# A change to a kernel

A Trainium2 kernel in raw Bass for eight cores. Each change is traced through the code before it is run; then its result is given, and at the end why.

## The inputs

The reference program's inputs, by name, type and shape, before any split over the cores:

~~~text
x: float32 [16, 256, 128]
ctx_1024: float32 [16, 64, 128]
mask_BxS2_bf0: bool [16, 64]
mask_BxS2_bk0: bool [16, 64]
g_xattn: float32 [2]
g_ffn: float32 [2]
L0_xattn_Wq: float32 [128, 128]
L0_xattn_bq: float32 [128]
L0_xattn_Wk: float32 [128, 128]
L0_xattn_bk: float32 [128]
L0_xattn_Wv: float32 [128, 128]
L0_xattn_bv: float32 [128]
L0_xattn_Wo: float32 [128, 128]
L0_xattn_bo: float32 [128]
L0_ffn_router_w: float32 [128, 4]
L0_ffn_router_b: float32 [4]
L0_ffn_w1: float32 [4, 128, 512]
L0_ffn_w3: float32 [4, 128, 512]
L0_ffn_w2: float32 [4, 512, 128]
L1_xattn_ln_x_w: float32 [128]
L1_xattn_ln_x_b: float32 [128]
L1_xattn_ln_l_w: float32 [128]
L1_xattn_ln_l_b: float32 [128]
L1_xattn_Wq: float32 [128, 512]
L1_xattn_Wkv: float32 [128, 1024]
L1_xattn_q_scale: float32 [64]
L1_xattn_k_scale: float32 [64]
L1_xattn_Wo: float32 [512, 128]
L1_xattn_ln_o_w: float32 [128]
L1_xattn_ln_o_b: float32 [128]
L1_ffn_Wg: float32 [8, 128]
L1_ffn_routing_bias: float32 [8]
L1_ffn_W1: float32 [8, 341, 128]
L1_ffn_W2: float32 [8, 341, 128]
L1_ffn_W3: float32 [8, 128, 341]
L1_ffn_Ws1: float32 [341, 128]
L1_ffn_Ws2: float32 [341, 128]
L1_ffn_Ws3: float32 [128, 341]
~~~

## The kernel

This version passes the check below. Parts that the changes do not touch are left out, as marked.

~~~python
from contextlib import ExitStack
import concourse.bass as bass
import numpy as np
from concourse import mybir
F32 = mybir.dt.float32
F32R = mybir.dt.float32r
I32 = mybir.dt.int32
U8 = mybir.dt.uint8
ACT = mybir.ActivationFunctionType
ALU = mybir.AluOpType
AX = mybir.AxisListType
P = 128
NCORES = 8
NB, NT, NCTX = 16 // NCORES, 256, 64
TOK, CTX = NB * NT, NB * NCTX
TILES = TOK // P
H0, C0 = 16, 8
H1, C1 = 8, 64
INNER = H1 * C1
KEYS = NT + NCTX
F0, F1 = 512, 341
E0, K0, E1, K1 = 4, 2, 8, 4
QPOS = NT - NCTX
NEG = -float(np.finfo(np.float32).max)
LN_EPS = 1e-5
MAGIC = 0x5F3759DF
COLS = ["bq", "bq_swap", "bk", "bk_swap", "bv", "ln_l_w", "ln_l_b", "ln_x_w", "ln_x_b", "q_scale", "k_scale"]
ROWS = {"bo": P, "bv": P, "router_b": E0, "routing_bias": E1, "ln_o_w": P, "ln_o_b": P, "g": 4}
# ... lines 29 to 32 left out
NROWS = _n
class Layer:
    def __init__(self, name, experts, hidden, routed, top, g):
# ... lines 36 to 40 left out
        self.order += [(e, f) for e in range(experts) for f in range(whole * P, hidden)]
        self.hidden = len(self.order)
        self.units = -(-self.hidden // P)
        self.width = [min(P, self.hidden - u * P) for u in range(self.units)]
        self.pattern, self.patterns = [], []
        for u in range(self.units):
            owners = [self.order[u * P + i][0] for i in range(self.width[u])]
            if self.shared and set(owners) == {0}:
                self.pattern.append(None)
# ... lines 50 to 52 left out
            self.pattern.append(self.patterns.index(owners))
        self.first_unit = [self.pattern.index(p) for p in range(len(self.patterns))]
        self.gated = [u for u in range(self.units) if self.pattern[u] is not None]
    def gated_through(self, u):
        return sum(v <= u for v in self.gated)
    def spreads_at(self, u):
        return [p for p, v in enumerate(self.first_unit) if max(v, GATES_IN + 1) == u]
    @property
    def cols(self):
        return 2 * self.hidden + self.units * P
    def at(self, u):
        return u * 3 * P
    def unit_cols(self, u):
        return 2 * self.width[u] + P
    def high_slot(self, u):
        return u + 1 if u < self.gated[0] else max(u + 1, GATES_IN + 2)
    def down_slot(self, u):
        return u + 3 if u < self.gated[0] else max(u + 3, GATES_IN + 3 + (u - self.gated[0] + 1) // 2)
H_BUFS, HS_BUFS = 6, 4
GATES_IN = 2
L0 = Layer("f0", E0, F0, E0, K0, 2)
L1 = Layer("f1", E1 + 1, F1, E1, K1, 3)
SEL_AT = {L0.name: 0, L1.name: len(L0.patterns) * P}
SEL_COLS = (len(L0.patterns) + len(L1.patterns)) * P
SEL_ROWS = 2 * L1.gates
WA_COLS = 3 * INNER
def pieces(cols, step):
    return [(at, min(step, cols - at)) for at in range(0, cols, step)]
def by_units(L, n):
    return [(L.at(u), sum(L.unit_cols(v) for v in range(u, min(u + n, L.units)))) for u in range(0, L.units, n)]
W0_UNITS, W1_UNITS = 2, 3
W0_PIECES, WA_PIECES, W1_PIECES = by_units(L0, W0_UNITS), pieces(WA_COLS, WA_COLS // 2), by_units(L1, W1_UNITS)
W1_IN_L0 = 8
def constants():
# ... lines 87 to 91 left out
    cos, sin = (np.tile(a, (1, H0)).T.astype(np.float32) for a in (cos, sin))
# ... lines 93 to 99 left out
    tri0, tri1 = (np.tile(np.tril(np.ones((n, n), np.float32), -1).reshape(1, n * n), (P, 1)) for n in (E0, E1))
    sel = np.zeros((SEL_ROWS, SEL_COLS), np.float32)
    for L in (L0, L1):
        for n, owners in enumerate(L.patterns):
            for i, e in enumerate(owners):
# ... lines 105 to 107 left out
CST = {"cos_k": (0, 64), "sin_k": (64, 128), "cos_q": (128, 192), "sin_q": (192, 256),
       "head_of": (256, 260), "vhalf": (260, 276), "barred": (276, 340), "tri0": (340, 356), "tri1": (356, 420)}
NCST = CST["tri1"][1]
def lay_out(a):
# ... lines 112 to 114 left out
    both = lambda v: np.tile(v, P // C1)
# ... lines 116 to 123 left out
    cat9 = lambda shared, w: np.concatenate([shared[None], w])
    def ffn(L, up, gate, down):
        e, h = (np.array(v) for v in zip(*L.order))
        rows = np.zeros((L.units * P, P), np.float32)
        rows[:L.hidden] = down[e, h]
        ups, gates = up[e, :, h].T, gate[e, :, h].T
        return f(*(part for u in range(L.units) for part in (
            ups[:, u * P:u * P + L.width[u]], gates[:, u * P:u * P + L.width[u]], rows[u * P:(u + 1) * P])))
    n1 = lambda n: cat9(a[f"L1_ffn_Ws{n}"], a[f"L1_ffn_W{n}"]).transpose(0, 2, 1)
    return {
# ... lines 134 to 143 left out
        "wo1": np.ascontiguousarray(a["L1_xattn_Wo"].reshape(4, P, P).transpose(1, 0, 2)),
        "w0": ffn(L0, a["L0_ffn_w1"], a["L0_ffn_w3"], a["L0_ffn_w2"]),
        "wa": f(a["L1_xattn_Wq"], a["L1_xattn_Wkv"]),
        "w1": ffn(L1, n1(1), n1(2), n1(3)),
    }
def build(nc, ins, out):
    ctx = ExitStack()
    ds = bass.ds
    with ctx:
        def sb(name, shape, dt=F32, scope=ctx):
            return scope.enter_context(nc.sbuf_tensor(name, shape, dt))
        def sem(name):
            return ctx.enter_context(nc.semaphore(name))
# ... lines 157 to 160 left out
        rows = sb("rows", [P, NROWS])
        cols = sb("cols", [P, len(COLS)])
        rw = sb("rw", [P, E0 + E1])
        rw_r = sb("rw_r", [P, 2 * (E0 + E1)], F32R)
# ... lines 165 to 173 left out
        def split_weights(name, n, scope):
            raw_scope = ExitStack()
            raw = sb(f"{name}_raw", [P, n], scope=raw_scope)
            raw_scope.close()
            return raw, sb(f"{name}_lo", [P, n], F32R, scope=scope), sb(f"{name}_hi", [P, n], F32R, scope=scope)
        wa_raw, wa_lo, wa_hi = split_weights("wa", WA_COLS, ctx)
        w1_raw, w1_lo, w1_hi = split_weights("w1", L1.cols, ctx)
        scope_b = ExitStack()
        xs_hi, xs_lo = (sb(n, [P, TOK], F32R, scope=scope_b) for n in ("xs_hi", "xs_lo"))
        act_t = sb("act_t", [P, 2, TOK], scope=scope_b)
        h32 = sb("h32", [P, H_BUFS, TOK], scope=scope_b)
        h_hi, h_lo = (sb(n, [P, HS_BUFS, TOK], F32R, scope=scope_b) for n in ("h_hi", "h_lo"))
        acc = sb("acc", [P, TOK], scope=scope_b)
        lg, lgd, gex = (sb(n, [P, TILES, E1], scope=scope_b) for n in ("lg", "lgd", "gex"))
        ghot = sb("ghot", [P, TILES, L1.gates], scope=scope_b)
        gred = sb("gred", [P, 3, TILES], scope=scope_b)
        cmp_gt, cmp_eq = (sb(n, [P, TILES, E1 * E1], scope=scope_b) for n in ("cmp_gt", "cmp_eq"))
        g2 = sb("g2", [P, TILES, 2 * L1.gates], F32R, scope=scope_b)
        gT = sb("gT", [2 * L1.gates, TOK], F32R, scope=scope_b)
        w0_raw, w0_lo, w0_hi = split_weights("w0", L0.cols, scope_b)
        scope_b.close()
        scope_a = ExitStack()
# ... lines 196 to 236 left out
        bank = [ctx.enter_context(nc.psum_tensor(f"bank{i}", [P, 512], F32)) for i in range(8)]
        def C(name):
            a, b = CST[name]
            return cst[:, a:b]
        def col(name):
            k = COLS.index(name)
            return cols[:, k:k + 1]
        def row(name):
            a, b = ROW_AT[name]
            return rows[:, a:b]
        def wide(ap, n):
            return ap.unsqueeze(1).to_broadcast([P, n, ap.shape[1]])
        ctx_loaded, xq_loaded, xr_loaded, small_loaded, late_loaded, sel_loaded, stored = (sem(n) for n in (
            "ctx_loaded", "xq_loaded", "xr_loaded", "small_loaded", "late_loaded", "sel_loaded", "stored"))
        w0_loaded = [sem(f"w0_loaded_{i}") for i in range(len(W0_PIECES))]
        wa_loaded = [sem(f"wa_loaded_{i}") for i in range(len(WA_PIECES))]
        w1_loaded = [sem(f"w1_loaded_{i}") for i in range(len(W1_PIECES))]
        w0_hi_made, wa_hi_made, w1_hi_made = sem("w0_hi_made"), sem("wa_hi_made"), sem("w1_hi_made")
        w0_lo_made, wa_lo_made, w1_lo_made = (sem(n) for n in ("w0_lo_made", "wa_lo_made", "w1_lo_made"))
# ... lines 256 to 271 left out
        class FfnSems:
            def __init__(self, L):
                self.rows, self.turned, self.x_hi, self.x_lo, self.logits, self.shifted, self.gate_exp, self.gates, \
                    self.gates_turned, self.gT, self.up, self.silu, self.h, self.gated, self.hi, self.lo, self.down, \
                    self.spread, self.y_read, self.y_turned, self.x = (sem(f"{L.name}_{n}") for n in (
                        "rows", "turned", "x_hi", "x_lo", "logits", "shifted", "gate_exp", "gates", "gates_turned",
                        "gT", "up", "silu", "h", "gated", "hi", "lo", "down", "spread", "y_read",
                        "y_turned", "x"))
        S_OF = {L0.name: FfnSems(L0), L1.name: FfnSems(L1)}
        A_BANKS, B_BANKS, Y_BANK, X_BANK = (0, 1), (2, 3, 6), 4, 7
        G_BANKS = (5, X_BANK)
        START = [("p", "q", 0), ("p", "q", 1), ("p", "k", 0), ("p", "k", 1), ("tq", 0, 0), ("tq", 0, 2),
                 ("p", "v", 0), ("p", "v", 1), ("p", "k", 2), ("p", "k", 3), ("tc", 0, 0), ("tk", 0, 0), ("tk", 0, 2)]
        RAMP = [("p", "q", 2), ("p", "q", 3)]
        BESIDE_SLOT = {0: ([], [("tq", 1, 0), ("tq", 1, 2)]),
                       1: ([("p", "v", 2), ("p", "v", 3)], [("tk", 1, 0), ("tk", 1, 2)]),
                       4: ([], [("o", 0, 0)])}
        END = [("o", 1, 0)]
        WORK = START + RAMP + [w for both in BESIDE_SLOT.values() for part in both for w in part] + END
        QK_TILES = [w for w in WORK if w[0] == "p" and w[1] != "v"]
        V_TILES = [w for w in WORK if w[0] == "p" and w[1] == "v"]
        TQ, TK = [w for w in WORK if w[0] == "tq"], [w for w in WORK if w[0] in ("tc", "tk")]
        TURNS = [w for w in WORK if w[0] in ("tq", "tc", "tk")]
        PROJECTED = [w for w in WORK if w[0] == "p"]
        def read_of(w):
            if w[0] == "p":
                return (c_v, V_TILES.index(w) + 1) if w[1] == "v" else (c_sq, QK_TILES.index(w) + 1)
            if w[0] == "o":
                return c_yd, w[1] + 1
            return (c_tq, TQ.index(w) + 1) if w[0] == "tq" else (c_tk, TK.index(w) + 1)
        def bank_of(w):
            return bank[5 + WORK.index(w) % 2]
        def sum_at(kind, t):
            return 1 + 4 * (t // 2) + 2 * (kind == "k") + t % 2
        SLOTS = NB * 4
        AHEAD = 2
        PT_BANKS = (2, 3, 7)
        MIDDLE_BY_ACT = SLOTS - 2
        def beside(m):
            return BESIDE_SLOT.get(m, ([], []))
        block = ctx.enter_context(nc.Block())
        @block.sync
        def _(sp):
            rows_x = ins["x"].rearrange("(b t p) d -> p t b d", p=P, t=2)
            tiles_x = x[:, :, :].rearrange("p (b t) d -> p t b d", t=2)
            sp.dma_start(tiles_x[:, 1], rows_x[:, 1]).then_inc(xq_loaded, 16)
            sp.dma_start(ctxr[:, :], ins["ctx"]).then_inc(ctx_loaded, 16)
            for dst, name in ((ctxT[:, :], "ctxT"), (eye[:, :], "eye"), (wA[:, :, :], "wA"), (cols[:, :], "cols"),
                              (rows[:, :], "rows"), (cst[:, :], "cst"), (pad[:, :], "pad")):
                sp.dma_start(dst, ins[name]).then_inc(small_loaded, 16)
            sp.dma_start(tiles_x[:, 0], rows_x[:, 0]).then_inc(xr_loaded, 16)
            for n, (at, width) in enumerate(W0_PIECES):
                sp.dma_start(w0_raw[:, at:at + width], ins["w0"][:, at:at + width]).then_inc(w0_loaded[n], 16)
            for dst, name in ((kmask[:, :, :], "kmask"), (rw[:, :], "rw"), (wo1[:, :, :], "wo1")):
                sp.dma_start(dst, ins[name]).then_inc(late_loaded, 16)
            for n, (at, width) in enumerate(WA_PIECES):
                sp.dma_start(wa_raw[:, at:at + width], ins["wa"][:, at:at + width]).then_inc(wa_loaded[n], 16)
            for n, (at, width) in enumerate(W1_PIECES):
                sp.dma_start(w1_raw[:, at:at + width], ins["w1"][:, at:at + width]).then_inc(w1_loaded[n], 16)
            rows_out = out.rearrange("(t p) d -> p t d", p=P)
            for b in range(NB):
                sp.wait_ge(S_OF[L1.name].x, b + 1)
                sp.dma_start(rows_out[:, 2 * b:2 * b + 2, :], x[:, 2 * b:2 * b + 2, :]).then_inc(stored, 16)
            sp.wait_ge(stored, 16 * NB)
        SMALL, LATE = 7 * 16, 3 * 16
        @block.gpsimd
        def _(pool):
            def lo_part(raw, hi, lo, at, width):
                return pool.tensor_tensor(lo[:, at:at + width], raw[:, at:at + width],
                                          hi[:, at:at + width].bitcast(F32), ALU.subtract)
            def w1_lo_part(u):
                pool.wait_ge(w1_hi_made, u + 1)
                lo_part(w1_raw, w1_hi, w1_lo, L1.at(u), L1.unit_cols(u)).then_inc(w1_lo_made, 1)
            def h_low(L, u):
                S, w = S_OF[L.name], L.width[u]
                if u >= HS_BUFS:
                    pool.wait_ge(S.down, u - HS_BUFS + 1)
                pool.wait_ge(S.hi, u + 1)
                pool.tensor_tensor(h_lo[0:w, u % HS_BUFS, :], h32[0:w, u % H_BUFS, :],
                                   h_hi[0:w, u % HS_BUFS, :].bitcast(F32), ALU.subtract).then_inc(S.lo, 1)
            def p_normed(m, t):
                pool.wait_ge(c_rd, 2 * m + t + 1)
                for it in (2 * t, 2 * t + 1):
                    p = sc[:, m % 3, it, :]
                    ins_ = pool.tensor_tensor(p, p, smalls[m % 3][:, 3, it:it + 1].to_broadcast([P, KEYS]), ALU.mult)
                ins_.then_inc(c_pn, 1)
            pool.dma_start(sel[:, :], ins["sel"]).then_inc(sel_loaded, 16)
            for n, piece in enumerate(W0_PIECES):
                pool.wait_ge(w0_hi_made, n + 1)
                lo_part(w0_raw, w0_hi, w0_lo, *piece).then_inc(w0_lo_made, 1)
            for n, piece in enumerate(WA_PIECES):
                pool.wait_ge(wa_hi_made, n + 1)
                lo_part(wa_raw, wa_hi, wa_lo, *piece).then_inc(wa_lo_made, 1)
            for u in range(L0.units):
                h_low(L0, u)
                if u % 2:
                    w1_lo_part(u // 2)
            rest = list(range(W1_IN_L0, L1.units))
            pool.wait_ge(c_rq, 1)
            keys = kc32[:, :].rearrange("p (h c) -> p h c", h=H1)
            pool.tensor_tensor(keys, keys, rqb[:, 1, 0:H1].unsqueeze(2).to_broadcast([P, H1, C1]), ALU.mult)\
                .then_inc(c_kcn, 1)
            for m in range(SLOTS):
                for t in range(2):
                    p_normed(m, t)
                for n in rest[m::SLOTS]:
                    w1_lo_part(n)
            for u in range(L1.units):
                h_low(L1, u)
        @block.tensor
        def _(pe):
            def keep_clock_up(n):
                for _ in range(n):
                    pe.matmul(bank[0][:, :], eye[:, :], wo1[:, :, :].rearrange("p a b -> p (a b)"), start=True, stop=True)
            def pass_a():
                pe.wait_ge(small_loaded, SMALL)
                pe.matmul(bank[1][:, 0:CTX], wA[:, 2, :], ctxT[:, :], start=True, stop=True)
                pe.matmul(bank[1][:, CTX:2 * CTX], wA[:, 3, :], ctxT[:, :], start=True, stop=True).then_inc(a_k, 1)
                pe.wait_ge(a_ctxdup, 1)
                for b in range(NB):
                    mm = pe.matmul(bank[2][:, b * P:(b + 1) * P], ctxdup[:, b, :, :].rearrange("p a b -> p (a b)"),
                                   wA[:, 4, :], start=True, stop=True)
                mm.then_inc(a_vp, 1)
                pe.wait_ge(a_xq, 1)
                for b in range(NB):
                    mm = pe.transpose(bank[0][:, b * P:(b + 1) * P], xn[:, 2 * b + 1, :], eye[:, :])
                mm.then_inc(a_t, 1)
                pe.wait_ge(a_xqT, 1)
                qin = xqT[:, :, :].rearrange("p a b -> p (a b)")
                pe.matmul(bank[0][:, 256:384], wA[:, 0, :], qin, start=True, stop=True)
                pe.matmul(bank[0][:, 384:512], wA[:, 1, :], qin, start=True, stop=True).then_inc(a_qp, 1)
                pe.wait_ge(a_kdone, 1)
                pe.matmul(bank[5][:, 0:NB], wA[:, 4, :], mctx[:, :], start=True, stop=True).then_inc(a_k, 1)
                pe.wait_ge(c_cn, 1)
                pe.transpose(bank[6][:, 0:CTX], ctxr[:, :], eye[:, :]).then_inc(c_ct, 1)
                pe.wait_ge(a_q, 1)
                for g in range(4):
                    for b in range(NB):
                        mm = pe.matmul(bank[1 + g][64 * b:64 * b + 64, 0:256], qT[32 * g:32 * g + 32, b, :],
                                       kbd[32 * g:32 * g + 32, b, :, :].rearrange("p a b -> p (a b)"),
                                       start=True, stop=True)
                    mm.then_inc(a_s, 1)
                pe.wait_ge(a_om, 1)
                for b in range(NB):
                    mm = pe.matmul(bank[0][:, b * P:(b + 1) * P], om_rows[:, b, :], wA[:, 5, :], start=True, stop=True)
                mm.then_inc(a_early, 1)
                for g in range(4):
                    pe.wait_ge(a_exp, g + 1)
                    if g == 0:
                        pe.wait_ge(c_c32, 1)
                        pe.wait_ge(a_om, 1)
                    for h in (2 * g, 2 * g + 1):
                        mm = pe.transpose(bank[5 + h // 4][:, (h % 4) * P:(h % 4 + 1) * P],
                                          pr[:, 2 * h:2 * h + 2, :].rearrange("p a b -> p (a b)"), eye[:, :])
                    if g % 2:
                        mm.then_inc(a_pt, 1)
                pe.wait_ge(a_kb, 1)
                for h in range(8):
                    if h % 4 == 0:
                        pe.wait_ge(a_pT, h // 4 + 1)
                    for b in range(NB):
                        mm = pe.matmul(bank[7][64 * b:64 * b + 64, 16 * h:16 * h + 16], pT[:, h, 64 * b:64 * b + 64],
                                       vbd[:, b, h, :], start=True, stop=True)
                mm.then_inc(a_pv, 1)
                pe.wait_ge(a_on, 1)
                pe.transpose(bank[7][:, P:2 * P], on[:, :], eye[:, :]).then_inc(a_ot, 1)
                pe.wait_ge(a_oT, 1)
                for b in range(NB):
                    mm = pe.matmul(bank[5][:, b * P:(b + 1) * P], oT[:, b, :], wA[:, 5, :], start=True, stop=True)
                mm.then_inc(a_y, 1)
            def c_context():
                pe.wait_ge(wa_lo_made, len(WA_PIECES))
                for to, w0 in ((bank[1], INNER), (bank[2], 2 * INNER)):
                    for q, (xt, wt) in enumerate(((ctx_hi, wa_hi), (ctx_hi, wa_lo), (ctx_lo, wa_hi))):
                        mm = pe.matmul(to[:, :], xt[:, :], wt[:, w0:w0 + INNER], start=(q == 0), stop=(q == 2))
                    mm.then_inc(c_kvc, 1)
            def ffn(L, w_hi, w_lo, split_done):
                S, G = S_OF[L.name], L.gates
                def logits():
                    pe.wait_ge(S.x_lo, 1)
                    r0 = 0 if L is L0 else 2 * E0
                    for t in range(TILES):
                        o, part = t * 2 * L.E, slice(t * P, (t + 1) * P)
                        pe.matmul(bank[X_BANK][:, o:o + 2 * L.E], xs_hi[:, part], rw_r[:, r0:r0 + 2 * L.E],
                                  start=True, stop=False, skip_group_check=True)
                        mm = pe.matmul(bank[X_BANK][:, o:o + L.E], xs_lo[:, part], rw_r[:, r0:r0 + L.E],
                                       start=False, stop=True, skip_group_check=True)
                    mm.then_inc(S.logits, 1)
                def up(u):
                    w = L.width[u]
                    if u >= len(A_BANKS):
                        pe.wait_ge(S.silu, u - len(A_BANKS) + 1)
                    if u >= len(B_BANKS):
                        pe.wait_ge(S.h, u - len(B_BANKS) + 1)
                    split_done(u)
                    a, b = (bank[A_BANKS[u % 2]], L.at(u)), (bank[B_BANKS[u % 3]], L.at(u) + w)
# ... lines 468 to 475 left out
                    mm.then_inc(S.up, 1)
                def down(u):
                    w, at = L.width[u], L.at(u) + 2 * L.width[u]
                    pe.wait_ge(S.hi, u + 1)
                    for q, (wt, ht) in enumerate(((w_hi, h_hi), (w_lo, h_hi), (w_hi, h_lo))):
                        if q == 2:
                            pe.wait_ge(S.lo, u + 1)
                        mm = pe.matmul(bank[Y_BANK][:, :], wt[0:w, at:at + P], ht[0:w, u % HS_BUFS, :],
                                       start=(u == 0 and q == 0), stop=(u == L.units - 1 and q == 2))
                    mm.then_inc(S.down, 1)
                pe.wait_ge(S.rows, 1)
                for t in range(TILES):
                    mm = pe.transpose(bank[X_BANK][:, t * P:(t + 1) * P], xn[:, t, :], eye[:, :])
                mm.then_inc(S.turned, 1)
                pe.wait_ge(S.x_hi, 1)
                for u in range(L.units):
                    up(u)
                    if u == GATES_IN:
# ... lines 494 to 497 left out
                        mm.then_inc(S.gates_turned, 1)
                    for v in range(L.units):
                        if L.down_slot(v) == u:
                            down(v)
                    for p in L.spreads_at(u):
                        pe.wait_ge(S.gT, 1)
                        if p >= len(G_BANKS):
                            last = max(v for v in L.gated if L.pattern[v] == p - len(G_BANKS))
                            pe.wait_ge(S.gated, L.gated_through(last))
                        at = SEL_AT[L.name] + p * P
                        pe.matmul(bank[G_BANKS[p % 2]][:, :], sel[0:2 * G, at:at + P], gT[0:2 * G, :], start=True,
                                  stop=True).then_inc(S.spread, 1)
                for v in range(L.units):
                    if L.down_slot(v) >= L.units:
                        down(v)
                pe.wait_ge(S.y_read, 1)
                for t in range(TILES):
                    mm = pe.transpose(bank[X_BANK][:, t * P:(t + 1) * P], acc[:, t * P:(t + 1) * P], eye[:, :])
                mm.then_inc(S.y_turned, 1)
            def c_work(w):
# ... lines 518 to 520 left out
                if w[0] == "p":
                    _, kind, t = w
                    w0 = {"q": 0, "k": INNER, "v": 2 * INNER}[kind]
                    hi, lo = kv_hi[:, t * P:(t + 1) * P], kv_lo[:, t * P:(t + 1) * P]
                    for q, (xt, wt) in enumerate(((hi, wa_hi), (hi, wa_lo), (lo, wa_hi))):
                        if n == 0 and q == 2:
                            pe.wait_ge(c_lo, 1)
# ... lines 528 to 554 left out
            def c_scores(m, t):
                b, g = divmod(m, 4)
                pe.wait_ge(c_tq, TQ.index(("tq", b, g // 2 * 2)) + 1)
                pe.wait_ge(c_tk, TK.index(("tk", b, g // 2 * 2)) + 1)
                if m + t > 0:
                    pe.wait_ge(c_sm, 4 * m + 2 * t)
                for half in range(2):
                    part = slice(64 * half, 64 * half + 64)
                    pe.matmul(bank[half][:, 0:KEYS], qcT[part, b, g, t * P:(t + 1) * P], kcT[part, b, g, :],
                              start=True, stop=True).then_inc(c_s, 1)
# ... lines 565 to 593 left out
            def pass_c():
# ... lines 595 to 604 left out
                for t in range(2):
                    c_work(RAMP[t])
                    c_scores(1, t)
                for m in range(SLOTS):
                    first, second = beside(m)
                    for w in first:
                        c_work(w)
                    if m + AHEAD < SLOTS:
                        c_scores(m + AHEAD, 0)
                    for kt in range(3):
                        c_turn_p(m, kt)
                    for w in second:
                        c_work(w)
                    if m + AHEAD < SLOTS:
                        c_scores(m + AHEAD, 1)
                    c_values(m)
# ... lines 621 to 626 left out
            pe.wait_ge(sel_loaded, 16)
            ffn(L0, w0_hi, w0_lo, lambda u: pe.wait_ge(w0_lo_made, u // W0_UNITS + 1))
            c_context()
            keep_clock_up(3)
            pass_c()
            pe.wait_ge(c_yd, NB)
            keep_clock_up(4)
            ffn(L1, w1_hi, w1_lo, lambda u: pe.wait_ge(w1_lo_made, u + 1))
        @block.scalar
        def _(act):
            def hi_part(raw, hi, at, width):
                return act.copy(hi[:, at:at + width], raw[:, at:at + width])
            def w0_hi_part(n):
                act.wait_ge(w0_loaded[n], 16)
                hi_part(w0_raw, w0_hi, *W0_PIECES[n]).then_inc(w0_hi_made, 1)
            def w1_hi_part(u):
                act.wait_ge(w1_loaded[u // W1_UNITS], 16)
                hi_part(w1_raw, w1_hi, L1.at(u), L1.unit_cols(u)).then_inc(w1_hi_made, 1)
            def pass_a():
                act.wait_ge(small_loaded, SMALL)
# ... lines 647 to 657 left out
                act.copy(ctx_hi[:, :], ctx32[:, :]).then_inc(c_chi, 1)
                for n in range(len(W0_PIECES) - 1):
                    w0_hi_part(n)
                for g in range(4):
                    part = slice(4 * g, 4 * g + 4)
                    act.wait_ge(a_sm, g + 1)
                    act.activation(pr[:, part, :], sm[:, part, :], ACT.Exp).then_inc(a_exp, 1)
                w0_hi_part(len(W0_PIECES) - 1)
                for k in range(2):
                    act.wait_ge(a_pt, k + 1)
# ... lines 668 to 677 left out
            def c_context_in():
                act.wait_ge(c_kvc, 1)
                act.copy(kc32[:, :], bank[1][:, :])
                act.activation(sq[:, 1, :], bank[1][:, :], ACT.Square).then_inc(c_csq, 1)
                act.wait_ge(c_kvc, 2)
                act.copy(vc32[:, :], bank[2][:, :]).then_inc(c_vc, 1)
            def ffn(L):
                S, E, G = S_OF[L.name], L.E, L.gates
                def silu(u):
                    w = L.width[u]
                    act.wait_ge(S.up, u + 1)
                    if u >= 2:
                        act.wait_ge(S.h, u - 1)
                    act.activation(act_t[0:w, u % 2, :], bank[A_BANKS[u % 2]][0:w, :], ACT.Silu).then_inc(S.silu, 1)
                def h_high(u):
                    w = L.width[u]
                    act.wait_ge(S.h, u + 1)
                    if L.pattern[u] is not None:
                        act.wait_ge(S.gated, L.gated_through(u))
                    if u >= HS_BUFS:
                        act.wait_ge(S.down, u - HS_BUFS + 1)
                    act.copy(h_hi[0:w, u % HS_BUFS, :], h32[0:w, u % H_BUFS, :]).then_inc(S.hi, 1)
                act.wait_ge(S.turned, 1)
                act.copy(xs_hi[:, :], bank[X_BANK][:, :]).then_inc(S.x_hi, 1)
                act.wait_ge(S.shifted, 1)
                act.activation(gex[:, :, 0:E], lgd[:, :, 0:E], ACT.Exp).then_inc(S.gate_exp, 1)
                for u in range(L.units):
                    silu(u)
                    if u == GATES_IN:
                        act.wait_ge(S.gates_turned, 1)
                        act.copy(gT[0:2 * G, :], bank[X_BANK][0:2 * G, :]).then_inc(S.gT, 1)
                    for v in range(L.units):
                        if L.high_slot(v) == u:
                            h_high(v)
                    if L is L0:
                        for v in (2 * u - 2, 2 * u - 1):
                            if 0 <= v < L1.units:
                                w1_hi_part(v)
                for v in range(L.units):
                    if L.high_slot(v) >= L.units:
                        h_high(v)
                if L is L0:
                    act.activation(warm[:, :], tg[:, 0:1], ACT.Exp)
                act.wait_ge(S.down, L.units)
                act.copy(acc[:, :], bank[Y_BANK][:, :]).then_inc(S.y_read, 1)
            def c_inputs():
                act.wait_ge(c_t, 1)
                for to, done in ((kv_hi, c_hi), (lat32, c_lat32)):
                    act.activation(to[:, :], bank[7][:, :], ACT.Identity, scale=col("ln_l_w"),
                                   bias=col("ln_l_b")).then_inc(done, 1)
# ... lines 728 to 756 left out
            def c_exps(m, t):
                b, g = divmod(m, 4)
                small = smalls[m % 3]
                act.wait_ge(c_nb, 2 * m + t + 1)
                for it in (2 * t, 2 * t + 1):
                    s_ = sc[:, m % 3, it, :]
                    at = (1 + 4 * b + t) * H1 + 2 * g + it % 2
                    ins_ = act.activation(s_, s_, ACT.Exp, scale=rqb[:, 1, at:at + 1], bias=small[:, 1, it:it + 1],
                                          accum_out=small[:, 2, it:it + 1])
                ins_.then_inc(c_exp, 1)
            def c_p_in(m):
                b = m // 4
                if m >= 2:
                    act.wait_ge(c_pv, m - 1)
                act.wait_ge(c_pt, 3 * m + 1)
                act.copy(pcT[:, m % 2, 0, :], bank[PT_BANKS[0]][:, :]).then_inc(c_p0, 1)
                if m >= MIDDLE_BY_ACT:
                    act.wait_ge(c_pt, 3 * m + 2)
                    act.copy(pcT[:, m % 2, 1, :], bank[PT_BANKS[1]][:, :]).then_inc(c_p1, 1)
                act.wait_ge(c_pt, 3 * m + 3)
                part = slice(NCTX * b, NCTX * (b + 1))
                act.copy(pcT[part, m % 2, 2, :], bank[PT_BANKS[2]][part, :]).then_inc(c_p2, 1)
            def c_o_in(m):
                b, g = divmod(m, 4)
                act.wait_ge(c_pv, m + 1)
                act.copy(ocT[:, b, g, :], bank[4][:, 0:NT]).then_inc(c_o, 1)
            def pass_c():
# ... lines 784 to 790 left out
                for t in range(2):
                    c_work(RAMP[t])
                    c_exps(1, t)
                for m in range(SLOTS):
                    first, second = beside(m)
                    for w in first:
                        c_work(w)
                    c_p_in(m)
                    if m + AHEAD < SLOTS:
                        c_exps(m + AHEAD, 0)
                    for w in second:
                        c_work(w)
                    if m + AHEAD < SLOTS:
                        c_exps(m + AHEAD, 1)
                    c_o_in(m)
            pass_a()
            ffn(L0)
            pass_c()
            ffn(L1)
        @block.vector
        def _(dve):
            done = [0]
            def link(ins_):
                done[0] += 1
                ins_.then_inc(own, 1)
                dve.wait_ge(own, done[0])
# ... lines 817 to 832 left out
            def tile(t):
                return x[:, t, :]
            def row_stats(tiles):
                for t in tiles:
                    ins_ = dve.bn_stats(stat[:, t, :], tile(t))
                link(ins_)
                for t in tiles:
                    ins_ = dve.bn_aggr(mv[:, t, :], stat[:, t, :])
                link(ins_)
            def rows_in(tiles, mul=1.0, add=LN_EPS):
                some = range(TILES)[tiles]
                r = rsqrt(mv[:, tiles, 1], len(some), mul, add)
                for i, t in enumerate(some):
                    ins_ = dve.tensor_scalar(xn[:, t, :], tile(t), mv[:, t, 0:1], r[:, i:i + 1], ALU.subtract, ALU.mult)
                return ins_
            def a_add(product, t):
                xs = x[:, :, :].rearrange("p (b t) d -> p t b d", t=2)[:, t]
                link(dve.tensor_tensor(ytmp[:, :, :], product.rearrange("p (b d) -> p b d", b=NB), wide(row("bo"), NB),
                                       ALU.add))
                return dve.scalar_tensor_tensor(out=xs, in0=ytmp[:, :, :], scalar=tg[:, 0:1], in1=xs,
                                                op0=ALU.mult, op1=ALU.add)
            def pass_a():
# ... lines 855 to 863 left out
                for b in range(NB):
                    t = 2 * b + 1
                    ins_ = dve.tensor_scalar(xn[:, t, :], tile(t), mv[:, t, 0:1], r[:, t - 1:t], ALU.subtract, ALU.mult)
                ins_.then_inc(a_xq, 1)
                dve.tensor_scalar(ctxr[:, :], ctxr[:, :], mv[:, 2, 0:1], r[:, 1:2], ALU.subtract, ALU.mult)\
                   .then_inc(c_cn, 1)
                dve.wait_ge(small_loaded, SMALL)
# ... lines 871 to 900 left out
                for g in range(4):
# ... lines 902 to 906 left out
                    dve.tensor_tensor(sm[:, part, :], sm[:, part, :],
                                      sred[:, 0, part].unsqueeze(2).to_broadcast([P, 4, NCTX]), ALU.subtract)\
                       .then_inc(a_sm, 1)
                dve.wait_ge(gate_ready, 1)
# ... lines 911 to 917 left out
                dve.wait_ge(c_chi, 1)
                dve.tensor_tensor(ctx_lo[:, :], ctx32[:, :], ctx_hi[:, :].bitcast(F32), ALU.subtract).then_inc(c_clo, 1)
                dve.wait_ge(a_pv, 1)
                dve.tensor_tensor(on[:, :].rearrange("p (h c) -> p h c", h=H0),
# ... lines 922 to 927 left out
                for r0, c0, n in ((0, 0, E0), (2 * E0, E0, E1)):
                    ins_ = dve.tensor_tensor(rw_r[:, r0 + n:r0 + 2 * n], rw[:, c0:c0 + n],
                                             rw_r[:, r0:r0 + n].bitcast(F32), ALU.subtract)
                ins_.then_inc(rw_ready, 1)
                rows_in(slice(0, TILES, 2))
                dve.wait_ge(a_y, 1)
                link(a_add(bank[5][:, 0:256], 1))
                row_stats((1, 3))
            def ffn(L):
                S, E, G, sh = S_OF[L.name], L.E, L.gates, L.shared
                hot = ghot[:, :, sh:sh + E]
                def route():
                    dve.wait_ge(S.logits, 1)
                    two = bank[X_BANK][:, 0:2 * TILES * E].rearrange("p (t e) -> p t e", t=TILES)
                    l, d = lg[:, :, 0:E], lgd[:, :, 0:E]
                    bias, tri = ("router_b", "tri0") if L is L0 else ("routing_bias", "tri1")
                    link(dve.tensor_tensor(l, two[:, :, E:2 * E], wide(row(bias), TILES), ALU.add))
                    link(dve.tensor_tensor(l, two[:, :, 0:E], l, ALU.add))
                    link(dve.tensor_reduce(gred[:, 0, :], l, AX.X, ALU.max))
                    dve.tensor_tensor(d, l, gred[:, 0, :].unsqueeze(2).to_broadcast([P, TILES, E]), ALU.subtract)\
                       .then_inc(S.shifted, 1)
                    flat_gt, flat_eq = cmp_gt[:, :, 0:E * E], cmp_eq[:, :, 0:E * E]
                    gt, eq = (a.rearrange("p t (a b) -> p t a b", a=E) for a in (flat_gt, flat_eq))
                    other = l.unsqueeze(2).to_broadcast([P, TILES, E, E])
                    mine = l.unsqueeze(3).to_broadcast([P, TILES, E, E])
                    dve.tensor_tensor(gt, other, mine, ALU.is_gt)
                    link(dve.tensor_tensor(eq, other, mine, ALU.is_equal))
                    link(dve.tensor_tensor(flat_eq, flat_eq, wide(C(tri), TILES), ALU.mult))
                    link(dve.tensor_tensor(gt, gt, eq, ALU.add))
                    link(dve.tensor_reduce(hot, gt, AX.X, ALU.add))
                    link(dve.tensor_scalar(hot, hot, float(L.K), None, ALU.is_lt))
                    dve.wait_ge(S.gate_exp, 1)
                    link(dve.tensor_tensor(hot, hot, gex[:, :, 0:E], ALU.mult))
                    link(dve.tensor_reduce(gred[:, 1, :], hot, AX.X, ALU.add))
                    link(dve.reciprocal(gred[:, 2, :], gred[:, 1, :]))
                    link(dve.tensor_scalar(gred[:, 2, :], gred[:, 2, :], tg[:, L.g:L.g + 1], None, ALU.mult))
                    if sh:
                        dve.tensor_copy(ghot[:, :, 0:1], tg[:, L.g:L.g + 1].unsqueeze(1).to_broadcast([P, TILES, 1]))
                    link(dve.tensor_tensor(hot, hot, gred[:, 2, :].unsqueeze(2).to_broadcast([P, TILES, E]), ALU.mult))
                    link(dve.tensor_copy(g2[:, :, 0:G], ghot[:, :, 0:G]))
                    dve.tensor_tensor(g2[:, :, G:2 * G], ghot[:, :, 0:G], g2[:, :, 0:G].bitcast(F32), ALU.subtract)\
                       .then_inc(S.gates, 1)
                def hidden(u):
                    w = L.width[u]
                    a, b = act_t[0:w, u % 2, :], bank[B_BANKS[u % 3]][0:w, :]
                    dve.wait_ge(S.silu, u + 1)
                    if u >= H_BUFS:
                        dve.wait_ge(S.lo, u - H_BUFS + 1)
                    h = h32[0:w, u % H_BUFS, :]
                    if L.pattern[u] is None:
                        ins_ = dve.scalar_tensor_tensor(out=h, in0=a, scalar=tg[0:w, L.g:L.g + 1], in1=b,
                                                        op0=ALU.mult, op1=ALU.mult)
                    else:
                        ins_ = dve.tensor_tensor(h, a, b, ALU.mult)
                    ins_.then_inc(S.h, 1)
                def gate(u):
                    w, p = L.width[u], L.pattern[u]
                    if p is None:
                        return
                    h = h32[0:w, u % H_BUFS, :]
                    dve.wait_ge(S.spread, p + 1)
                    dve.wait_ge(S.h, u + 1)
                    dve.tensor_tensor(h, h, bank[G_BANKS[p % 2]][0:w, :], ALU.mult).then_inc(S.gated, 1)
                rows_in(slice(1, TILES, 2) if L is L0 else slice(2, TILES)).then_inc(S.rows, 1)
                dve.wait_ge(S.x_hi, 1)
                dve.tensor_tensor(xs_lo[:, :], bank[X_BANK][:, :], xs_hi[:, :].bitcast(F32), ALU.subtract)\
                   .then_inc(S.x_lo, 1)
                route()
                for u in range(L.units):
                    hidden(u)
                    for v in range(L.units):
                        if max(v, GATES_IN + 1) == u:
                            gate(v)
                dve.wait_ge(S.y_turned, 1)
                for b in range(NB):
                    xs = x[:, 2 * b:2 * b + 2, :]
                    y = bank[X_BANK][:, b * NT:(b + 1) * NT].rearrange("p (t d) -> p t d", t=2)
                    dve.tensor_tensor(xs, y, xs, ALU.add).then_inc(S.x, 1)
            def c_setup_all():
                for b in range(NB):
                    dve.memset(key_row[:, b, 0:NT], 0.0)
                    dve.tensor_scalar(key_row[:, b, NT:KEYS], kmask[:, b, :], 1.0, -NEG / 2, ALU.subtract, ALU.mult)
                for k, name in enumerate(("ln_o_w", "ln_o_b")):
                    dve.tensor_scalar(lno[:, k, :], row(name), tg[:, 1:2], None, ALU.mult)
                link(dve.tensor_scalar(qks[:, :], col("q_scale"), col("k_scale"), float(C1 ** 0.5), ALU.mult, ALU.mult))
                dve.engine_nop().then_inc(c_setup, 1)
            def c_sum(n, source):
                dve.tensor_reduce(ss[:, n, :], source.rearrange("p (h c) -> p h c", h=H1), AX.X, ALU.add)\
                   .then_inc(c_ss, 1)
            def c_work(w):
                if w[0] == "p" and w[1] != "v":
                    n = QK_TILES.index(w)
                    dve.wait_ge(c_sq, n + 1)
                    c_sum(sum_at(w[1], w[2]), sq[:, n % 2, :])
            def scaled(keys, n):
                inv = rqb[:, 1, n * H1:(n + 1) * H1].unsqueeze(2).to_broadcast([P, H1, C1])
                k3 = keys.rearrange("p (h c) -> p h c", h=H1)
                return dve.tensor_tensor(k3, k3, inv, ALU.mult)
            def c_norms(b):
                n0, n1 = (0, 5) if b == 0 else (5, 9)
                dve.wait_ge(c_ss, 5 if b == 0 else 9)
                rsqrt(ss[:, n0:n1, :].rearrange("p j h -> p (j h)"), (n1 - n0) * H1, least=1e-24, buf=rqb, at=n0 * H1)
                dve.engine_nop().then_inc(c_rq, 1)
                dve.wait_ge(c_qk, QK_TILES.index(("p", "k", 2 * b + 1)) + 1)
                for t in (2 * b, 2 * b + 1):
                    ins_ = scaled(k32[:, t, :], sum_at("k", t))
                ins_.then_inc(c_kn, 1)
            def c_masked(m, t):
                b, g = divmod(m, 4)
                small = smalls[m % 3]
                if m >= 3:
                    dve.wait_ge(c_pt, 3 * (m - 2))
                for half in range(2):
                    it = 2 * t + half
                    dve.wait_ge(c_s, 4 * m + it + 1)
                    dve.tensor_tensor_reduce(sc[:, m % 3, it, :], bank[half][:, 0:KEYS], key_row[:, b, :], 1.0, NEG,
                                             ALU.add, ALU.max, small[:, 0, it:it + 1]).then_inc(c_sm, 1)
                dve.wait_ge(c_sm, 4 * m + 2 * t + 2)
                r = rqb[:, 1, :].rearrange("p (j h) -> p j h", h=H1)[:, 1 + 4 * b + t, 2 * g:2 * g + 2]
                dve.scalar_tensor_tensor(out=small[:, 1, 2 * t:2 * t + 2], in0=small[:, 0, 2 * t:2 * t + 2],
                                         scalar=-1.0, in1=r, op0=ALU.mult, op1=ALU.mult).then_inc(c_nb, 1)
            def c_reciprocals(m, t):
                small = smalls[m % 3]
                part = slice(2 * t, 2 * t + 2)
                dve.wait_ge(c_exp, 2 * m + t + 1)
                dve.reciprocal(small[:, 3, part], small[:, 2, part]).then_inc(c_rd, 1)
            def c_p_in(m):
                if m >= 2:
                    dve.wait_ge(c_pv, m - 1)
                dve.wait_ge(c_pt, 3 * m + 2)
                dve.tensor_copy(pcT[:, m % 2, 1, :], bank[PT_BANKS[1]][:, :]).then_inc(c_p1, 1)
            def c_y_stats(b):
                y = bank_of(("o", b, 0))
                xs = x[:, 2 * b:2 * b + 2, :]
# ... lines 1062 to 1069 left out
                for t in range(2):
                    ins_ = dve.scalar_tensor_tensor(out=yn[:, t, :], in0=y[:, t * P:(t + 1) * P],
                                                    scalar=c_mv[:, t, 0:1], in1=lno[:, 0, :],
                                                    op0=ALU.subtract, op1=ALU.mult)
                ins_.then_inc(c_yd, 1)
            def c_add(b):
                r = rsqrt(c_mv[:, :, 1], 2)
                dve.wait_ge(c_yd, b + 1)
                for t in range(2):
                    ins_ = dve.scalar_tensor_tensor(out=tile(2 * b + t), in0=yn[:, t, :], scalar=r[:, t:t + 1],
                                                    in1=tile(2 * b + t), op0=ALU.mult, op1=ALU.add)
                link(ins_)
                row_stats((2 * b, 2 * b + 1))
            def pass_c():
                dve.wait_ge(S_OF[L0.name].x, NB)
                row_stats(range(TILES))
                rows_in(slice(0, TILES), 1.0 + LN_EPS, LN_EPS * LN_EPS).then_inc(c_xn, 1)
# ... lines 1087 to 1089 left out
                dve.wait_ge(c_lat32, 1)
                dve.tensor_tensor(kv_lo[:, :], lat32[:, :], kv_hi[:, :].bitcast(F32), ALU.subtract).then_inc(c_lo, 1)
                for w in START[:4]:
                    c_work(w)
# ... lines 1094 to 1105 left out
                c_reciprocals(1, 1)
                for m in range(SLOTS):
                    first, second = beside(m)
                    for w in first:
                        c_work(w)
                    if m + AHEAD < SLOTS:
                        c_masked(m + AHEAD, 0)
                    if m < MIDDLE_BY_ACT:
                        c_p_in(m)
                    for w in second:
                        c_work(w)
                    if m + AHEAD < SLOTS:
                        c_masked(m + AHEAD, 1)
                        c_reciprocals(m + AHEAD, 0)
                    if m == 0:
                        c_norms(1)
                    if m + AHEAD < SLOTS:
                        c_reciprocals(m + AHEAD, 1)
                    if m == SLOTS - 3:
                        c_y_stats(0)
                    if m == SLOTS - 2:
                        c_add(0)
                rows_in(slice(0, 2))
                c_y_stats(1)
                c_add(1)
            pass_a()
            ffn(L0)
            pass_c()
            ffn(L1)
PER_CORE = ("x", "ctx_1024", "mask_BxS2_bf0", "mask_BxS2_bk0")
def kernel(**inputs):
# ... lines 1137 to 1142 left out
    ins = {k: nc.dram_tensor(f"in_{k}", a.shape, mybir.dt.from_np(a.dtype), kind="ExternalInput").ap()
           for k, a in arrays[0].items()}
    out = nc.dram_tensor("out_x", (TOK, P), F32, kind="ExternalOutput").ap()
# ... lines 1146 to 1149 left out
~~~

## The check

Each version is built for the chip and then run in the instruction-level simulator with its race detector on. The run must end, and the outputs must be finite and agree with the reference within bounds. A version can fail by a data race, a semaphore race, a deadlock, NaN or inf, wrong values, a read of memory that it has not written, or a refusal by the build. The simulator fills memory that was never written with NaN and refuses most reads of bytes that still belong to an earlier tile.

## Change 1, to the kernel above

~~~diff
--- before.py
+++ after.py
@@ -342,13 +342,6 @@
             def w1_lo_part(u):
                 pool.wait_ge(w1_hi_made, u + 1)
                 lo_part(w1_raw, w1_hi, w1_lo, L1.at(u), L1.unit_cols(u)).then_inc(w1_lo_made, 1)
-            def h_low(L, u):
-                S, w = S_OF[L.name], L.width[u]
-                if u >= HS_BUFS:
-                    pool.wait_ge(S.down, u - HS_BUFS + 1)
-                pool.wait_ge(S.hi, u + 1)
-                pool.tensor_tensor(h_lo[0:w, u % HS_BUFS, :], h32[0:w, u % H_BUFS, :],
-                                   h_hi[0:w, u % HS_BUFS, :].bitcast(F32), ALU.subtract).then_inc(S.lo, 1)
             def p_normed(m, t):
                 pool.wait_ge(c_rd, 2 * m + t + 1)
                 for it in (2 * t, 2 * t + 1):
@@ -363,7 +356,7 @@
                 pool.wait_ge(wa_hi_made, n + 1)
                 lo_part(wa_raw, wa_hi, wa_lo, *piece).then_inc(wa_lo_made, 1)
             for u in range(L0.units):
-                h_low(L0, u)
+                pool.wait_ge(S_OF[L0.name].h, u + 1)
                 if u % 2:
                     w1_lo_part(u // 2)
             rest = list(range(W1_IN_L0, L1.units))
@@ -376,8 +369,6 @@
                     p_normed(m, t)
                 for n in rest[m::SLOTS]:
                     w1_lo_part(n)
-            for u in range(L1.units):
-                h_low(L1, u)
         @block.tensor
         def _(pe):
             def keep_clock_up(n):
@@ -988,6 +979,13 @@
                     dve.wait_ge(S.spread, p + 1)
                     dve.wait_ge(S.h, u + 1)
                     dve.tensor_tensor(h, h, bank[G_BANKS[p % 2]][0:w, :], ALU.mult).then_inc(S.gated, 1)
+                def h_low(u):
+                    w = L.width[u]
+                    if u >= HS_BUFS:
+                        dve.wait_ge(S.down, u - HS_BUFS + 1)
+                    dve.wait_ge(S.hi, u + 1)
+                    dve.tensor_tensor(h_lo[0:w, u % HS_BUFS, :], h32[0:w, u % H_BUFS, :],
+                                      h_hi[0:w, u % HS_BUFS, :].bitcast(F32), ALU.subtract).then_inc(S.lo, 1)
                 rows_in(slice(1, TILES, 2) if L is L0 else slice(2, TILES)).then_inc(S.rows, 1)
                 dve.wait_ge(S.x_hi, 1)
                 dve.tensor_tensor(xs_lo[:, :], bank[X_BANK][:, :], xs_hi[:, :].bitcast(F32), ALU.subtract)\
@@ -998,6 +996,12 @@
                     for v in range(L.units):
                         if max(v, GATES_IN + 1) == u:
                             gate(v)
+                    for v in range(L.units):
+                        if L.high_slot(v) + 1 == u:
+                            h_low(v)
+                for v in range(L.units):
+                    if L.high_slot(v) + 1 >= L.units:
+                        h_low(v)
                 dve.wait_ge(S.y_turned, 1)
                 for b in range(NB):
                     xs = x[:, 2 * b:2 * b + 2, :]
~~~

### Trace

1. The diff, hunk by hunk.
- Pool loses `h_low(L, u)`: waits on `S.down` and `S.hi`, a read of `h32` and `h_hi`, a write of `h_lo`, an increment of `S.lo`.
- Pool's L0 loop: `h_low(L0, u)` becomes `pool.wait_ge(S_OF[L0.name].h, u + 1)`; `w1_lo_part(u // 2)` on odd u stays.
- Pool's final L1 loop of `h_low` goes.
- Vector's `ffn` gains `h_low(u)`, with the same waits, operands and increment.
- Vector's unit loop calls `h_low(v)` after the gates, where `high_slot(v) + 1 == u`; a tail loop covers the rest before `S.y_turned`.

2. Coverage. L0 has 4 × 512 / 128 = 16 units. Its selection is unshared by the constructor's use (the setting of `shared` is left out), so `gated[0]` = 0 and `high_slot` = max(u+1, 4). Units 0 to 3 get high slot 4, hence low slot 5; unit 4 gets low slot 6; unit 13 gets 15; units 14 and 15 (16 and 17) fall to the tail. Each appears once, in ascending order. L1 has 9 × 341 = 3069 rows, so 24 units, the last 125 wide. The order's first part is left out; taking units 0 and 1 as the shared expert, `gated[0]` = 2. Low slots are then 2, 3, 5, 5, 6, ..., 23 for unit 21, with 22 and 23 in the tail. `S.lo` therefore counts units in order, as `down` needs.

3. Does Vector block itself at `dve.wait_ge(S.lo, u - H_BUFS + 1)`? The increments now come from this same queue. `hidden(6)` needs lo 1, and `h_low(0)` was issued in slot 5 (L0) or 2 (L1). `hidden(9)` needs lo 4, also from slot 5. `hidden(15)` needs lo 10, from `h_low(9)` in slot 11. In general the subtract for u-6 sits in slot u-4 or, at the start, slot 5 at latest. No self-wait is unmet.

4. Is there a cycle at the L0 start? Vector slot 5 is `hidden(5)`, `gate(5)`, `h_low(0..3)`.
- `hidden(5)` needs `silu(5)`, which needs `up(5)`. `up(5)` needs silu 4 and h 3, and precedes `down(0)` on the PE.
- `gate(5)` needs spread 2. If each expert fills four units, pattern 1 starts at unit 4 and is spread in PE slot 4, before `down(0)` (`down_slot(0)` = max(3, 5) = 5).
- `h_low(3)` needs hi 4. Scalar makes `h_high(0..3)` in slot 4, after `silu(4)` and gated 4; those gates are in Vector slot 3, and pattern 0's spread in PE slot 3.
Then lo 4 arrives, and `down(0)` in PE slot 5 can finish. This start proceeds.

5. A middle trip of L0. Vector slot 6: `hidden(6)` needs `up(6)`, behind `down(0)` on the PE, whose lo 1 came in slot 5. `h_low(4)` needs `S.down` 1 and hi 5. `h_high(4)` is in Scalar slot 5 and also needs down 1. `down(0)` depends on hi 1 and lo 1 only. PE slot 7 holds `down(3)` and `down(4)`: `down(4)` needs lo 5, from Vector slot 6, whose `hidden(6)` needs `up(6)`. PE slot 8 holds `down(5)` then spread 3: lo 6 comes in Vector slot 7, before the `gate(8)` that needs that spread. From u = 6, `down(u)` is in PE slot u+3 while `h_low(u)` is in Vector slot u+2, whose own inputs come from PE slots up to u+2. Its free-slot wait, down u-3, is met by a `down` in PE slot u-1 or sooner. The order is consistent.

6. L1's ungated start differs. `down(0)` is in PE slot 3 and needs lo 1 from Vector slot 2, where `hidden(2)` needs `up(2)` and `h_low(0)` needs hi 1 from Scalar slot 1. PE slot 3's spread follows `down(0)`, and Vector's `gate(2)` in slot 3 follows `h_low(0)`. `down(1)` in PE slot 4 needs lo 2: `h_low(1)` in Vector slot 3, after `gate(2)` and `gate(3)`, which need spread 1 from PE slot 3. `gate(4)` in Vector slot 4 needs spread 2, behind `down(1)`. `down(2)` is in slot 5, needing lo 3 from Vector slot 5; `gate(5)` there needs pattern 1 again, spread in slot 4. Later, even with a new pattern each unit from 18, PE slot 20 holds `down(17)` with lo 18 from Vector slot 19, before `gate(20)`. No loop closes.

7. Tails. L1: `h_low(22)` needs down 19 and hi 23; `h_low(23)` needs down 20 and hi 24. `down(19)` is in PE slot 22. Scalar's tail makes hi 24 after `gate(23)` and down 20. The PE tail does downs 21 to 23, whose lo 22 came in Vector slot 23. `S.y_turned` follows only after these subtracts. L0's tail (14, 15) has the same shape. Both drain.

8. Same-engine hazards on Vector. The Trainium skill says the DRAIN does not make a same-engine read-after-write safe, so a semaphore must stand between `gate(u)` writing `h32` and `h_low(u)` reading it. `h_high(u)` waits `S.gated`, `S.hi` follows it, and `h_low` waits `S.hi`. For an ungated unit `S.h` serves likewise. `hidden(u)` overwrites the buffer of u-6 only after waiting on `S.lo`, a completion. `h_lo` slot u%4 is rewritten after `down(u-4)`, which itself waited for that low part. All three orders rest on completions.

9. Which orders did Pool's removed waits supply? Pool in L0 now waits `S.h`, incremented by Vector alone, then reads and writes only `w1`. `w1_lo` takes the bytes of `w1_raw`, in the outer scope, and `w1_lo_part` keeps its own `w1_hi_made` wait. Parts 0 to 7 here and `rest` 8 to 23 still cover 24. Pool's step into pass C, writing `kc32`, waits `c_rq`, which Vector sets after `S.x` of L0; all readers of `h32`, `h_hi` and `h_lo` precede that through down, `y_read` and `y_turned`.

10. Could L1's `h_lo` writes meet Pool's late pass C work in shared space? The layout of the inner scope is left out. Pool's pass C results go on through `c_pn`; its consumer, `c_turn_p`, is left out. In print, `c_p_in` waits the turns' `c_pt`, and Vector and Scalar enter L1 behind those values. Other Vector writes of L1 to the same scope, such as `xs_lo` and `lg`, come even earlier than `h_low`. Between layers, Vector passed L0's `y_turned`, so no L0 `down` still reads `h_lo`. Nothing printed leaves the new write unordered.

11. Legality. Both inputs are SBUF views starting at partition 0, so the two-input quadrant hang condition does not apply; shapes are [w, 512] throughout. The output is F32R from a float32-bitcast subtract, the form already used for `xs_lo` on this engine. No PSUM bank is touched, so no bank collision is added. The arithmetic is unchanged, and allocation does not grow.

12. Weighing. The riskiest new access is Vector's own `h_low` feeding its own `hidden` and the PE's `down`. The schedule offset `L.high_slot(v) + 1 == u` puts every subtract before its `down_slot` can starve a gate, and `dve.wait_ge(S.hi, u + 1)` closes the data order. No fault was found; the remainder is in unprinted lines. The forecast is a pass.

Verdict before the run: it passes the check (chance of passing: 93 in 100).

### Result

The version failed with a data race.

~~~text
RaceCondition: Single-core race (core 0)
READ(w1_lo) without proper synchronization with prior op WRITE(w1_lo) which is Pool instruction #72, but this READ is only synchronized with Pool instructions through #71.
Prior Instruction I-222 :  PL TensorTensor wait:S[w1_hi_made]>=16 out=[dt.float32r@w1_lo_set+5760:[[9210, 128], [1, 384]]] in=[dt.float32@w1_raw_set+5760:[[9210, 128], [1, 384]], dt.float32@w1_hi_set+5760:[[9210, 128], [1, 384]]] op=AluOpType.subtract  update:S[w1_lo_made]++1
Current Instruction I-1221 :  PE Matmult out=[dt.float32@bank1_set:[[512, 128], [1, 512]]] in=[dt.float32r@xs_hi_set:[[512, 128], [1, 512]], dt.float32r@w1_lo_set+5760:[[9210, 128], [1, 128]]] start_tensor_calc=False stop_tensor_calc=False tile_size=(128, 128) tile_position=(0, 0) 
~~~

## Trying a fix

The PE Matmult reads `w1_lo` at column 5760 = 15 * 384, unit 15. Pool #72 writes it, and PE is ordered only through Pool #71. `up(15)` waits for `w1_lo_made` 16, but `rest[m::SLOTS]` issues 8, 16, 9, 17, ..., 15, 23. Count 16 comes after units 11 and 19; unit 15 brings 23. Pool's L1 `h_low` stood behind all parts, so `S.lo` in `down(0)` covered later `up` calls. Deleting that loop exposed the order. Likely the turns' wait on `c_pn` covers all but the last slot's parts. Step 9 counted the parts but not their order. A repair can make count u + 1 mean parts 0 to u. Ascending issue does so for every unit and keeps Vector's `h_low`; the other split loops already ascend.

~~~diff
--- before.py
+++ after.py
@@ -368,5 +368,5 @@
                 for t in range(2):
                     p_normed(m, t)
-                for n in rest[m::SLOTS]:
+                for n in rest[2 * m:2 * m + 2]:
                     w1_lo_part(n)
         @block.tensor
~~~

Slots 0 to 7 now take units 8 and 9 through 22 and 23, sixteen parts in all. Each PE wait for u + 1 therefore names the Pool write of unit u. Scalar makes all 24 high parts during L0, so earlier issue of a unit adds no blocked wait, and raw and low views share the same columns. No space or count total changes. The remaining risk is another order, in left-out lines, that Pool's removed L1 loop supplied. Chance of passing: 93 in 100.

The patched version passed the check.

The run confirms that ascending order ends the race; the patched version was not run on a chip. The patch cures the fault, adds no wait and keeps the change whole. It gives up only the strided order, and its fixed slice of two fits 16 parts over 8 slots, so larger unit counts would need another slice. What covers the parts before the last slot was likely, since those waits are in left-out lines. Ascending issue is one repair and not the only one: a PE wait for `w1_lo_made` 24 before L1's `up` calls would order the pair too.

## Why change 1 failed

The rule comes from the code: `pe.wait_ge(w1_lo_made, u + 1)` covers unit u only if unit u is among the first u + 1 parts that Pool makes; for every unit to be covered by its own count, that means ascending order. A unit that its count does not cover needs another order, such as `S.lo` gave. Before the change, Pool's `S.lo` ordered the PE after all parts. On a chip nothing orders the failing pair either: the Trainium skill says engines synchronize only through semaphores. Whether Pool would be late enough to corrupt `up(15)` is not run.

The trace in hindsight. Step 9 went wrong. "Parts 0 to 7 here and `rest` 8 to 23 still cover 24" checked that each unit is made, not in which order. It also listed what Pool loses as a waiter, but not what the PE loses when `.then_inc(S.lo, 1)` leaves Pool.

Writing out `rest[m::SLOTS]` beside `lambda u: pe.wait_ge(w1_lo_made, u + 1)` shows that count 10 stands for unit 16 while `up(9)` takes it for unit 9. Asking which units follow the last `p_normed` leaves 15 and 23.

Step 5 has a smaller slip: for u = 6 and 7 the free-slot wait is met by `down(2)` and `down(3)`, which sit in PE slots 6 and 7, so in slot u and not in u-1 or sooner. Both still come before slot u+2, so the order it concludes holds. Step 12's claim that no fault was found falls with step 9.

To carry over. When a change moves an increment to another engine, list what its waiters learned about the old engine's earlier work, and check that each remaining counted wait matches the order in which its producer increments.
